# A change to a kernel

A Trainium2 kernel in Tile for eight cores. Each change is traced through the code before it is run; then its result is given, and at the end why.

## The kernel

This version passes the check below. Parts that the changes do not touch are left out, as marked.

~~~python
import math
from concourse import mybir
import concourse.bass as bass
BF = mybir.dt.bfloat16
F32 = mybir.dt.float32
ALU = mybir.AluOpType
ACT = mybir.ActivationFunctionType
GROUPS = [list(range(8))]
PW = 134
NA = 3
ON_ACT = (0, 1, 4, 6, 8, 11, 13)
CLAMP = 25.0
NEG = 9007199254740992.0
SYNC = mybir.DependencyInfo(mybir.DependencyClass.Sync, mybir.DependencyReason.DATA)
def input_shard_spec():
    return {"x": (("core_a", "core_b", "hbm"), None)}
def kernel(tc, ins, outs):
    nc = tc.nc
    V, S, G, T = nc.vector, nc.scalar, nc.gpsimd, nc.tensor
    adj, x = ins["adj"], ins["x"]
    fpool = tc.sbuf_pool(name="fl", bufs=1)
    with fpool as fp:
        flag = fp.tile([1, 1], mybir.dt.int32, name="flag")
        network(tc, ins, outs, False, flag)
        unsafe = nc.values_load_multi_w_load_instructions(flag[0:1, 0:1], min_val=0, max_val=1)[1][0]
        with tc.If(unsafe > 0):
            network(tc, ins, outs, True, flag)
def network(tc, ins, outs, safe, flag):
    nc = tc.nc
    V, S, G, T = nc.vector, nc.scalar, nc.gpsimd, nc.tensor
    adj, x = ins["adj"], ins["x"]
    with tc.sbuf_pool(name="sb", bufs=1) as sb, tc.sbuf_pool(name="wk", bufs=2) as wk, \
            tc.psum_pool(name="pacc", bufs=1) as pacc, tc.psum_pool(name="pm", bufs=4) as pm:
        def bank(dt=F32, n=512):
            return pm.tile([128, n], dt, name="bank")
        def acc4():
            return [pacc.tile([128, 512], F32, name=f"acc{i}") for i in range(4)]
        S.preload_act_table_set("natural_log_exp_and_others")
        x_own = sb.tile([128, 4, 128], BF, name="x_own")
        nc.scalar.dma_start(out=x_own[:], in_=x[:, :].rearrange("(p q) f -> p q f", q=4))
        w0 = sb.tile([128, 128], BF, name="w0")
        nc.scalar.dma_start(out=w0[:], in_=ins["L0_gnn_W"][:, :])
        al = sb.tile([128, 1], BF, name="al")
        nc.sync.dma_start(out=al[:], in_=ins["L0_gnn_alpha"][:].unsqueeze(0).broadcast_to((128, 1)))
        bb = sb.tile([128, 128], BF, name="bb")
# ... lines 46 to 51 left out
        ff0, ff1 = [sb.tile([128, 2, 128], BF, name=n) for n in ("ff0", "ff1")]
        w2 = sb.tile([128, 128], BF, name="w2")
        aw = sb.tile([128, 2, 2], BF, name="aw")
        a2 = sb.tile([128, 2], BF, name="a2")
        gb = sb.tile([128, 4], BF, name="gb")
        for c in range(8):
            t = sb.tile([128, 4, 512], BF, name=f"A{c}", tag=f"A{c}")
# ... lines 59 to 72 left out
        warm = sb.tile([128, 128], BF, name="warm")
        V.memset(warm[:], 0.0)
        def warm_up(n, rhs=None):
            p = bank(F32, 128)
            for i in range(n):
                T.matmul(p[:], warm[:], warm[:] if rhs is None else rhs, start=True, stop=True)
        warm_up(34)
        ident = sb.tile([128, 128], BF, name="ident")
        V.memset(ident[:], 0.0)
        G.affine_select(out=ident[:], in_=ident[:], pattern=[[-1, 128]], compare_op=ALU.not_equal, fill=1.0, base=0, channel_multiplier=1)
        cst = sb.tile([128, 6], F32, name="cst")
# ... lines 84 to 90 left out
        bad = sb.tile([128, 31], F32, name="bad")
        one_row = sb.tile([1, 128], BF, name="one_row")
        G.memset(one_row[:], 1.0)
        tiny_row = sb.tile([1, 129], BF, name="tiny_row")
        G.memset(tiny_row[:], 0.0)
        G.memset(tiny_row[:, 128:129], 1e-30)
        if safe:
            ident32 = sb.tile([128, 128], F32, name="ident32")
            V.tensor_copy(ident32[:], ident[:])
        def bc(t):
            return t.unsqueeze(2).broadcast_to((128, 4, 128))
        def stats(src, mv, q):
            st = wk.tile([128, 6], F32, name="st", bufs=4)
            V.bn_stats(st[:], src)
            V.bn_aggr(mv[:, q, :], st[:])
        def add_mean(out, a, b, sign, mean=None):
            t = wk.tile([128, 2], F32, name="rowsum", bufs=4)
            V.scalar_tensor_tensor(out=out, in0=a, scalar=1.0, in1=b, op0=ALU.mult, op1=ALU.add, accum_out=t[:, 0:1])
            mean = t[:, 1:2] if mean is None else mean
            V.tensor_scalar(out=mean, in0=t[:, 0:1], scalar1=sign / 128, scalar2=None, op0=ALU.mult)
            return mean
        def exchange(evs, emit):
            with tc.collective(replica_groups=GROUPS, shared_outs=[e[:] for e in evs], sems=len(evs)) as cc:
                incs = [cc.remote_dma_broadcast_einops(e[:], emit(i), remote_sem=cc.sems[i], repeat="R p f -> S p R f") for i, e in enumerate(evs)]
                for i, e in enumerate(evs):
                    cc.wait_inc(cc.sems[i], incs[i], acquire=[e[:]])
        def evset(name, w=PW, n=4):
            return [sb.tile([128, 8, w], BF, name=f"{name}{i}", tag=f"ev{w}_{i}", bufs=2 if w == PW else 1) for i in range(n)]
        def rsqrt(mvv, name, bias, scale=1.0):
            sd = wk.tile([128, 4], F32, name="sd")
            S.activation(out=sd[:], in_=mvv, func=ACT.Ln, bias=bias, scale=scale)
            rs = sb.tile([128, 4], F32, name=name)
            S.activation(out=rs[:], in_=sd[:], func=ACT.Exp, scale=-0.5)
            return rs
        g32 = sb.tile([128, 4], F32, name="g32")
        Lg = sb.tile([128, 128], BF, name="Lg")
        Lc = sb.tile([128, 128], BF, name="Lc")
        tmpw = sb.tile([128, 2, 128], F32, name="tmpw")
        C2 = sb.tile([128, 128], BF, name="C2")
        b1rep = sb.tile([128, 128], BF, name="b1rep")
        b2rep = sb.tile([128, 128], BF, name="b2rep")
# ... lines 132 to 134 left out
        nident = sb.tile([128, 128], BF, name="nident")
# ... lines 136 to 142 left out
        adjT = sb.tile([128, 32, 512], BF, name="adjT", tag="adjT")[:]
        maskP = sb.tile([128, 33, 512], BF, name="maskP")
# ... lines 145 to 147 left out
        def l0_mm(r, s, q):
            T.matmul(o0[q][:, 0:129], adjT[:, s * 8 + r, q * 128:(q + 1) * 128], ev0[s][:, r, 0:129], start=r == 0 and s == 0, stop=r == 7 and s == 3)
# ... lines 150 to 165 left out
        def l0_mask(r, lo=0, hi=4):
            by_r = [t.rearrange("p (s r) i -> p r s i", r=8)[:, r, lo:hi] for t in (maskT, adjT)]
            V.tensor_scalar(out=by_r[0], in0=by_r[1], scalar1=0.0, scalar2=None, op0=ALU.is_gt)
# ... lines 169 to 172 left out
        w0T = sb.tile([128, 128], BF, name="w0T")
        S.copy(w0T[:], p[:])
        al2 = sb.tile([128, 2], F32, name="al2")
        ab = sb.tile([128, 2, 128], F32, name="ab")
        al1e = sb.tile([128, 1], F32, name="al1e")
        ra = sb.tile([128, 2, 4], F32, name="ra")
        pay0 = sb.tile([128, 4, PW], BF, name="pay0")
        own0 = sb.tile([128, 4, PW], BF, name="own0")
        G.memset(pay0[:, :, 129:PW], 0.0)
        mv0 = sb.tile([128, 4, 2], F32, name="mv0")
        g0 = sb.tile([128, 4, 128], BF, name="g0")
        st0 = sb.tile([128, 4, 6], F32, name="st0")
# ... lines 185 to 193 left out
        V.tensor_scalar(out=ab[:, 0, :], in0=bb[:], scalar1=al2[:, 0:1], scalar2=None, op0=ALU.mult)
        V.tensor_copy(pay0[:, :, 128:129], al2[:, 0:1].unsqueeze(1).broadcast_to((128, 4, 1)))
        V.tensor_scalar(out=ra[:, 0, :], in0=rs0[:], scalar1=al2[:, 0:1], scalar2=None, op0=ALU.mult)
# ... lines 197 to 200 left out
        gT0 = sb.tile([128, 512], BF, name="gT0")
# ... lines 202 to 207 left out
        def emit0(q):
            last = V.scalar_tensor_tensor(out=pay0[:, q, 0:128], in0=pv0[:, q * 128:(q + 1) * 128], scalar=ra[:, 0, q:q + 1], in1=ab[:, 0, :], op0=ALU.mult, op1=ALU.add)
            if q == 3:
                for d in late:
                    tc.add_manual_dep(d.ins, last.ins.name, SYNC, reason="broadcast first")
            return pay0[:, q, :]
        exchange(ev0, emit0)
        l0_tr(0, (1,))
        V.tensor_scalar(out=al2[:, 1:2], in0=al2[:, 0:1], scalar1=-1.0, scalar2=1.0, op0=ALU.mult, op1=ALU.add)
        V.tensor_scalar(out=al1e[:], in0=al2[:, 1:2], scalar1=1e-30, scalar2=None, op0=ALU.add)
        V.tensor_scalar(out=ra[:, 1, :], in0=rs0[:], scalar1=al2[:, 1:2], scalar2=None, op0=ALU.mult)
        l0_tr(1)
        V.tensor_copy(own0[:, :, 128:129], al1e[:].unsqueeze(1).broadcast_to((128, 4, 1)))
        V.tensor_scalar(out=ab[:, 1, :], in0=bb[:], scalar1=al1e[:], scalar2=None, op0=ALU.mult)
        for q in range(4):
            V.scalar_tensor_tensor(out=own0[:, q, 0:128], in0=pv0[:, q * 128:(q + 1) * 128], scalar=ra[:, 1, q:q + 1], in1=ab[:, 1, :], op0=ALU.mult, op1=ALU.add)
        l0_tr(2)
        def tr(in_, name):
            p = bank(BF, 128)
            T.transpose(p[:], in_, ident[:])
            t = sb.tile([128, 128], BF, name=name)
            S.copy(t[:], p[:])
            return t
        Wp, ff1c, br1 = [sb.tile([128, 129], BF, name=f"Wp{k}") for k in range(2)], [], []
        for k in range(2):
            G.tensor_copy(Wp[k][:, 128:129], ident[:, 127:128])
        wc = sb.tile([128, 4], BF, name="wc")
        gbias = sb.tile([128, 2], F32, name="gbias")
        gsum = sb.tile([128, 2], F32, name="gsum")
        Rall = sb.tile([128, 2, 130], BF, name="Rall")
        Rs = [Rall[:, k, :] for k in range(2)]
        W2 = sb.tile([128, 130], BF, name="W2")
        G.tensor_copy(W2[:, 0:128], w2[:])
        fTs, fgs = [], []
        w2T = sb.tile([128, 128], BF, name="w2T")
        def weights_scores():
            p = bank(BF, 256)
            for k in range(2):
                T.transpose(p[:, k * 128:(k + 1) * 128], ff0[:, k, :], ident[:])
            S.copy(Rall[:, :, 0:128], p[:].rearrange("p (k n) -> p k n", k=2))
            p2 = bank(F32, 4)
            for k in range(2):
                T.matmul(p2[:, 2 * k:2 * k + 2], ff0[:, k, :], aw[:, k, :], start=True, stop=True)
            V.tensor_copy(Rall[:, :, 128:130], p2[:].rearrange("p (k n) -> p k n", k=2))
            yield
            p4 = bank(F32, 8)
            for k in range(2):
                T.matmul(p4[:, 2 * k:2 * k + 2], Lc[:], Rs[k][:, 128:130], start=True, stop=True)
                T.matmul(p4[:, 4 + 2 * k:6 + 2 * k], b1rep[:], Rs[k][:, 128:130], start=True, stop=True)
            V.tensor_copy(wc[:].rearrange("p (n k) -> p k n", k=2), p4[:, 0:4].rearrange("p (k n) -> p k n", n=2))
            V.tensor_reduce(out=gsum[:], in_=p4[:, 4:8].rearrange("p (k n) -> p k n", n=2), axis=mybir.AxisListType.X, op=ALU.add)
        def weights_values(part):
            for k in range(2 if part == 0 else 0):
                p = bank(BF, 128)
                T.transpose(p[:], ff1[:, k, :], ident[:])
                t = sb.tile([128, 128], BF, name=f"ff1T{k}")
                S.copy(t[:], p[:])
                fTs.append(t)
                fg = sb.tile([128, 128], BF, name=f"fg{k}")
                S.activation(out=fg[:], in_=p[:], func=ACT.Copy, scale=g32[:, 2:3])
                fgs.append(fg)
            for k in range(2 if part == 0 else 0):
                p = bank(F32, 128)
                T.matmul(p[:], Lg[:], Rs[k][:, 0:128], start=True, stop=True)
                S.copy(Wp[k][:, 0:128], p[:])
            if part == 0:
                p = bank(BF, 128)
                T.transpose(p[:], w2[:], ident[:])
                S.copy(w2T[:], p[:])
                return
            p = bank(F32, 2)
            T.matmul(p[:], w2T[:], a2[:], start=True, stop=True)
            S.copy(W2[:, 128:130], p[:])
            for k in range(2):
                p = bank(F32, 128)
                T.matmul(p[:], b2rep[:], fTs[k][:], start=True, stop=True)
                br = sb.tile([128, 128], F32, name=f"br{k}")
                S.activation(out=br[:], in_=p[:], func=ACT.Copy, scale=0.5, bias=0.5)
                br1.append(br)
                p = bank(F32, 128)
                T.matmul(p[:], C2[:], fgs[k][:], start=True, stop=True)
                fc = sb.tile([128, 128], BF, name=f"ff1c{k}")
                S.copy(fc[:], p[:])
                ff1c.append(fc)
        ws = weights_scores()
# ... lines 293 to 298 left out
        for r in range(3, 7):
# ... lines 300 to 306 left out
            if r == 6:
                for q in range(4):
                    T.matmul(o0[q][:, 0:129], ident[:], own0[:, q, 0:129], start=False, stop=False)
                l0_mask(7, 0, 2)
                next(ws, None)
            else:
                for q in range(4):
                    for s in range(4):
# ... lines 315 to 323 left out
        for r in range(8):
            t = sb.tile([128, 4, 512], BF, name=f"C{r}", tag=f"A{r}")
# ... lines 326 to 329 left out
        dinv = sb.tile([128, 4], F32, name="dinv")
        ones = sb.tile([128, 1], BF, name="ones")
        V.memset(ones[:], 1.0)
        xx = sb.tile([128, 2, 4, 128], F32, name="xx", tag="ev4_1")
        nx1 = xx[:, 0]
        mv1 = sb.tile([128, 4, 2], F32, name="mv1")
        g1 = sb.tile([128, 4, 128], BF, name="g1")
        gT1 = sb.tile([128, 512], BF, name="gT1")
        pd = bank(F32, 16)
        pdv = pd[:].rearrange("p (q n) -> p q n", n=4)
        sg = sb.tile([128, 2, 4], F32, name="sg")
        mg = sb.tile([128, 4], F32, name="mg")
# ... lines 342 to 344 left out
        st1 = sb.tile([128, 4, 6], F32, name="st1")
        pts = [o0[q][:].bitcast(BF) for q in range(4)]
        def x1_stage(stage, q):
            sl = slice(q * 128, (q + 1) * 128)
            if stage == 0:
                V.reciprocal(dinv[:, q:q + 1], o0[q][:, 128:129])
                t2s[q] = wk.tile([128, 128], F32, name="t2", bufs=4)
                S.activation(out=t2s[q][:], in_=o0[q][:, 0:128], func=ACT.Relu, scale=dinv[:, q:q + 1])
            elif stage == 1:
                rows[q] = wk.tile([128, 1], F32, name="rowsum", bufs=4)
# ... lines 355 to 366 left out
            elif stage == 7:
                junk = wk.tile([128, 128], BF, name="junk")
# ... lines 369 to 371 left out
        msave = sb.tile([128, 4, 128], BF, name="msave")
        mdiag = sb.tile([128, 4, 128], BF, name="mdiag")
# ... lines 374 to 383 left out
        wv = wk.tile([128, 4], F32, name="wv")
        mg2 = wk.tile([128, 4], F32, name="mg2")
        V.scalar_tensor_tensor(out=mg2[:], in0=sg[:, 0, :], scalar=-1.0 / 16384, in1=sg[:, 0, :], op0=ALU.mult, op1=ALU.mult)
        V.scalar_tensor_tensor(out=mg2[:], in0=mv1[:, :, 1], scalar=16384 * 1e-5, in1=mg2[:], op0=ALU.mult, op1=ALU.add)
        x1_stage(7, 3)
        V.scalar_tensor_tensor(out=wv[:], in0=sg[:, 1, :], scalar=1.0 / 128, in1=mg2[:], op0=ALU.mult, op1=ALU.add)
        V.tensor_scalar(out=mg[:], in0=sg[:, 0, :], scalar1=-1.0 / 128, scalar2=None, op0=ALU.mult)
        V.tensor_scalar(out=gbias[:], in0=gsum[:], scalar1=CLAMP, scalar2=-CLAMP, op0=ALU.min, op1=ALU.max)
        V.tensor_scalar(out=gbias[:], in0=gbias[:], scalar1=0.99, scalar2=None, op0=ALU.mult)
        r2 = rsqrt(wv[:], "r2", eps2)
        ds = sb.tile([128, 4, 4], F32, name="ds")
        V.tensor_tensor(out=ds[:], in0=pdv[:, :, 0:4], in1=r2[:].unsqueeze(2).broadcast_to((128, 4, 4)), op=ALU.mult)
        dsc = sb.tile([128, 4, 4], F32, name="dsc")
        V.tensor_scalar(out=dsc[:], in0=ds[:], scalar1=CLAMP, scalar2=-CLAMP, op0=ALU.min, op1=ALU.max)
        pay1 = sb.tile([128, 2, 4, PW], BF, name="pay1")
        dv = ds[:, :, 2:4].rearrange("p q k -> p k q").unsqueeze(3)
        Fp = sb.tile([128, 4, 2], F32, name="Fp")
        Gc = sb.tile([128, 2, 4], BF, name="Gc")
        S.activation(out=Fp[:], in_=dsc[:, :, 2:4], func=ACT.Exp, scale=0.01)
        S.activation(out=Gc[:, 0, :], in_=dsc[:, :, 0], func=ACT.Exp, scale=0.99, bias=gbias[:, 0:1])
        rF = sb.tile([128, 4, 2], F32, name="rF")
        V.tensor_tensor(out=rF[:], in0=Fp[:], in1=r2[:].unsqueeze(2).broadcast_to((128, 4, 2)), op=ALU.mult)
# ... lines 406 to 408 left out
        S.activation(out=pay1[:, :, :, 133:134], in_=dsc[:, :, 2:4].rearrange("p q k -> p k q").unsqueeze(3), func=ACT.Exp, scale=0.99)
        S.activation(out=pay1[:, :, :, 127:128], in_=Fp[:].rearrange("p q k -> p k q").unsqueeze(3), func=ACT.Copy)
        S.activation(out=Gc[:, 1, :], in_=dsc[:, :, 1], func=ACT.Exp, scale=0.99, bias=gbias[:, 1:2])
        ev1 = [evset("ev1a"), evset("ev1b")]
        def emit1(i):
            k, q = i // 4, i % 4
            last = (V if k == 0 else G).tensor_scalar(out=pay1[:, k, q, 0:127], in0=g1[:, q, 0:127], scalar1=mg[:, q:q + 1], scalar2=rF[:, q, k:k + 1], op0=ALU.add, op1=ALU.mult)
            if i == 7:
                for d in c_late:
                    tc.add_manual_dep(d.ins, last.ins.name, SYNC, reason="broadcast first")
            return pay1[:, k, q, :]
        exchange(ev1[0] + ev1[1], emit1)
        V.scalar_tensor_tensor(out=bad[:, 0:2], in0=gsum[:], scalar=0.99, in1=gbias[:], op0=ALU.mult, op1=ALU.not_equal)
        V.tensor_tensor(out=bad[:, 2:18], in0=ds[:].rearrange("p q n -> p (q n)"), in1=dsc[:].rearrange("p q n -> p (q n)"), op=ALU.not_equal)
        Gk = []
        for k in range(2):
# ... lines 425 to 427 left out
            g = sb.tile([128, 512], BF, name=f"G{k}")
# ... lines 429 to 434 left out
        h1 = sb.tile([128, 4, 128], BF, name="h1")
        x1m = xx[:, 1]
        G.tensor_scalar(out=x1m, in0=nx1, scalar1=-1.0, scalar2=-1.0, op0=ALU.mult, op1=ALU.add)
        if not safe:
            TPa = sb.tile([128, 32, 512], BF, name="TPa", tag="adjT")
            TPb = sb.tile([128, 32, 512], BF, name="TPb")
            slots = [t[:, 4 * i:4 * i + 4, :] for t in (TPa, TPb) for i in range(8)]
        def steps(H, ev, sl, mm, total):
            count = [0]
            def group_mask(i):
                return maskT[:, i * 4:i * 4 + 4, :]
            def col(i, j):
                return ev[i // 2][:, 4 * (i % 2) + j, 132:134].bitcast(F32)
            def premask(i):
                V.tensor_tensor(out=sl[i], in0=H[:].unsqueeze(1).broadcast_to((128, 4, 512)), in1=group_mask(i), op=ALU.mult)
            def prehalf(x):
                i, j = x // 2, 2 * (x % 2)
                V.tensor_tensor(out=sl[i][:, j:j + 2, :], in0=H[:].unsqueeze(1).broadcast_to((128, 2, 512)), in1=group_mask(i)[:, j:j + 2, :], op=ALU.mult)
            def part(e, x, n):
                i, j = x // 4, x % 4
                e.tensor_tensor(out=sl[i][:, j:j + n, :], in0=sl[i][:, j:j + n, :], in1=group_mask(i)[:, j:j + n, :], op=ALU.mult)
            def scale1(i, j):
                V.tensor_scalar(out=sl[i][:, j, :], in0=H[:], scalar1=col(i, j), scalar2=1.0, op0=ALU.mult, op1=ALU.max)
            def scale(i):
                for j in range(4):
                    scale1(i, j)
            def relu1(i, j, pre):
                S.activation(out=sl[i][:, j, :], in_=sl[i][:, j, :] if pre else H[:], func=ACT.Relu, scale=col(i, j), bias=m1)
            def relu(i, pre):
                for j in range(4):
                    relu1(i, j, pre)
            def mask(e, i):
                e.tensor_tensor(out=sl[i], in0=sl[i], in1=group_mask(i), op=ALU.mult)
            def dve(i):
                scale(i)
                mask(V, i)
            def mult1(i, j, tiles):
                t = 4 * i + j
                mm(tiles[:, j, :], ev[t // 8], t, count[0] == 0, count[0] == total - 1)
                count[0] += 1
            def mult(i, tiles):
                for j in range(4):
                    mult1(i, j, tiles)
            return {"pm": premask, "ts": scale, "dv": dve, "ra": lambda i: relu(i, True), "rb": lambda i: relu(i, False),
                    "gm": lambda i: mask(G, i), "gh": lambda x: part(G, 2 * x, 2), "mh": lambda x: part(V, 2 * x, 2), "g1": lambda x: part(G, x, 1), "m1": lambda x: part(V, x, 1),
                    "t1": lambda x: scale1(x // 4, x % 4), "p": lambda x: mult1(x // 4, x % 4, sl[x // 4]), "m": lambda x: mult1(x // 4, x % 4, group_mask(x // 4)),
                    "r1": lambda x: relu1(x // 4, x % 4, True), "ph": prehalf, "M": lambda i: mult(i, group_mask(i)), "P": lambda i: mult(i, sl[i])}
        def safe_tiles(s_col, gsum_col, ev, alpha):
            def rows(col, name):
                hl = wk.tile([128, 2, 4], BF, name="hl")
                V.tensor_copy(hl[:, 0, :], col)
                V.tensor_tensor(out=hl[:, 1, :], in0=col, in1=hl[:, 0, :], op=ALU.subtract)
                pr = bank()
                for q in range(4):
                    for h in range(2):
                        T.matmul(pr[:, q * 128:(q + 1) * 128], hl[:, h, q:q + 1].broadcast_to((128, 128)), ident[:], start=h == 0, stop=h == 1)
                out = wk.tile([128, 512], F32, name=name, bufs=1)
                V.tensor_copy(out[:], pr[:])
                return out
            sf = wk.tile([128, 4], F32, name="sf")
            if gsum_col is None:
                V.tensor_copy(sf[:], s_col)
            else:
                V.tensor_scalar(out=sf[:], in0=s_col, scalar1=gsum_col, scalar2=None, op0=ALU.add)
            srow = rows(sf[:], "srow")
            dd = wk.tile([128, 2, 32], F32, name="dd")
            for s in range(4):
                V.tensor_tensor(out=dd[:, 0, s * 8:s * 8 + 8], in0=ev[s][:, :, 129], in1=ev[s][:, :, 130], op=ALU.add)
            V.tensor_scalar(out=dd[:, 1, :], in0=dd[:, 0, :], scalar1=CLAMP, scalar2=-CLAMP, op0=ALU.min, op1=ALU.max)
            V.tensor_scalar(out=dd[:, 1, :], in0=dd[:, 1, :], scalar1=-alpha, scalar2=None, op0=ALU.mult)
            def logits(t):
                e = wk.tile([128, 512], F32, name="sf_e")
                V.tensor_scalar(out=e[:], in0=srow[:], scalar1=dd[:, 0, t:t + 1], scalar2=None, op0=ALU.add)
                V.scalar_tensor_tensor(out=e[:], in0=e[:], scalar=alpha, in1=e[:], op0=ALU.mult, op1=ALU.max)
                V.tensor_tensor(out=e[:], in0=e[:], in1=maskT[:, t, :], op=ALU.mult)
                n = wk.tile([128, 512], F32, name="sf_n")
                V.tensor_scalar(out=n[:], in0=maskT[:, t, :], scalar1=NEG, scalar2=-NEG, op0=ALU.mult, op1=ALU.add)
                V.tensor_tensor(out=e[:], in0=e[:], in1=n[:], op=ALU.add)
                return e
            m = wk.tile([128, 512], F32, name="sf_m", bufs=1)
# ... lines 515 to 517 left out
            mx = wk.tile([128, 4], F32, name="sf_mx")
# ... lines 519 to 523 left out
            for t in range(32):
                e = logits(t)
                V.tensor_tensor(out=e[:], in0=e[:], in1=mrow[:], op=ALU.subtract)
                V.tensor_scalar(out=e[:], in0=e[:], scalar1=-200.0, scalar2=None, op0=ALU.max)
                P = wk.tile([128, 512], BF, name="sf_P")
                S.activation(out=P[:], in_=e[:], func=ACT.Exp, bias=dd[:, 1, t:t + 1])
                yield P[:], ev[t // 8], t, t == 31
        def column_degrees(q):
            if q == 0:
                cdeg.append(o1[0][:, 0:4])
            for r in range(8):
                for s in range(4):
                    T.matmul(cdeg[0][:, q:q + 1], Cv[r][:, s, q, :], ones[:], start=r == 0 and s == 0, stop=r == 7 and s == 3)
        def column_inverse():
            cz = sb.tile([128, 4], F32, name="cz")
            V.tensor_scalar(out=cz[:], in0=cdeg[0], scalar1=0.0, scalar2=None, op0=ALU.is_equal)
            V.tensor_tensor(out=ci[:], in0=cdeg[0], in1=cz[:], op=ALU.add)
            V.reciprocal(ci[:], ci[:])
            V.tensor_tensor(out=ci[:], in0=ci[:], in1=cz[:], op=ALU.subtract)
        cdeg = []
        ci = sb.tile([128, 4], F32, name="ci")
        o1 = acc4()
        mv2 = sb.tile([128, 4, 2], F32, name="mv2")
        g2 = sb.tile([128, 4, 128], BF, name="g2")
        nx2 = sb.tile([128, 4, 128], F32, name="nx2")
        x1y = sb.tile([128, 4, 128], F32, name="x1y")
        yys = sb.tile([128, 2, 4, 128], F32, name="yys", tag="ev4_0")
        gT2 = sb.tile([128, 512], BF, name="gT2")
        turns = [o1[2 + h][:].bitcast(BF) for h in range(2)]
        def l1_mm(k):
            def mm(tile, ev, t, first, last):
                T.matmul(o1[k][:], ev[:, t % 8, 0:128], tile, start=first, stop=last)
            return mm
        def post(k):
            ob = sb.tile([128, 512], BF, name=f"ob{k}")
            att = sb.tile([128, 4, 128], BF, name=f"att{k}")
            aT = sb.tile([128, 512], BF, name=f"aT{k}")
            rz = sb.tile([128, 4], F32, name=f"rz{k}")
            mva = sb.tile([128, 4, 2], F32, name=f"mva{k}")
            sta = sb.tile([128, 4, 6], F32, name=f"sta{k}")
            sda = sb.tile([128, 4], F32, name=f"sda{k}")
            ra1 = sb.tile([128, 4], F32, name=f"ra1_{k}")
            yy = yys[:, k]
            P = {}
            def part(name, q):
                if (name, q // 2) not in P:
                    P[name, q // 2] = bank(F32, 258)
                return P[name, q // 2][:, (q % 2) * 129:(q % 2) * 129 + 129]
            def sl(q):
                return slice(q * 128, (q + 1) * 128)
            def values(q):
                S.copy(ob[:, sl(q)], o1[k][:, sl(q)])
                T.matmul(part("pp", q), ob[:, sl(q)], Wp[k][:], start=True, stop=True)
            def residual(q):
                pq = part("pp", q)
                V.scalar_tensor_tensor(out=att[:, q, :], in0=pq[:, 0:128], scalar=rz[:, q:q + 1], in1=h1[:, q, :], op0=ALU.mult, op1=ALU.add)
            def recip(q):
                V.reciprocal(rz[:, q:q + 1], part("pp", q)[:, 128:129])
            def bn(q):
                V.bn_stats(sta[:, q, :], att[:, q, :])
            def aggr(q):
                V.bn_aggr(mva[:, q, :], sta[:, q, :])
            def turn(q):
                if k == 0 and q >= 2:
                    P["t", q] = bank(BF, 512)[:]
                else:
                    P["t", q] = turns[q % 2]
                T.transpose(P["t", q][:, sl(q)], att[:, q, :], ident[:])
            def turned(q):
                S.copy(aT[:, sl(q)], P["t", q][:, sl(q)])
                T.matmul(part("pf", q)[:, 0:128], aT[:, sl(q)], ff1c[k][:], start=True, stop=True)
            def variance(q):
                h = slice(q, q + 2)
                S.activation(out=sda[:, h], in_=mva[:, h, 1], func=ACT.Ln, bias=eps4, scale=4.0)
                S.activation(out=ra1[:, h], in_=sda[:, h], func=ACT.Exp, scale=-0.5)
            def elu(q):
                V.scalar_tensor_tensor(out=yy[:, q, :], in0=part("pf", q)[:, 0:128], scalar=ra1[:, q:q + 1], in1=br1[k][:], op0=ALU.mult, op1=ALU.add)
                e = wk.tile([128, 128], F32, name="e", bufs=4)
                S.activation(out=e[:], in_=yy[:, q, :], func=ACT.Exp, bias=melu, scale=2.0)
                P["e", q] = e
            def elu2(q):
                V.scalar_tensor_tensor(out=yy[:, q, :], in0=P["e", q][:], scalar=0.5, in1=yy[:, q, :], op0=ALU.min, op1=ALU.max)
            def add(q):
                if k == 0:
                    G.tensor_tensor(out=x1y[:, q, :], in0=yy[:, q, :], in1=x1m[:, q, :], op=ALU.add)
                else:
                    V.scalar_tensor_tensor(out=nx2[:, q, :], in0=yy[:, q, :], scalar=-1.0, in1=x1y[:, q, :], op0=ALU.mult, op1=ALU.subtract, accum_out=sum2[:, q:q + 1])
            def gate(q):
                S.activation(out=g2[:, q, :], in_=nx2[:, q, :], func=ACT.Relu, scale=-128.0, bias=sum2[:, q:q + 1])
            return {"val": values, "res": residual, "turn": turn, "turned": turned, "var": variance, "elu": elu, "elu2": elu2, "add": add, "rz": recip, "bn": bn, "ag": aggr, "gt": gate}
        def h1_all(_):
            for q in range(4):
                V.tensor_scalar(out=h1[:, q, :], in0=g1[:, q, :], scalar1=rs1[:, q:q + 1], scalar2=None, op0=ALU.mult)
        pv = []
        def l2_square(q):
            junk = wk.tile([128, 128], BF, name="junk")
            if q < 2:
                S.activation(out=junk[:], in_=nx2[:, q, :], func=ACT.Square, scale=128.0 ** 0.5, accum_out=sq2[:, q:q + 1])
            else:
                V.scalar_tensor_tensor(out=junk[:], in0=nx2[:, q, :], scalar=128.0, in1=nx2[:, q, :], op0=ALU.mult, op1=ALU.mult, accum_out=sq2[:, q:q + 1])
        def l2_var(_):
            V.tensor_tensor(out=vr2[:], in0=sum2[:], in1=sum2[:], op=ALU.mult)
            V.tensor_tensor(out=vr2[:], in0=sq2[:], in1=vr2[:], op=ALU.subtract)
            V.tensor_scalar(out=vr2[:], in0=vr2[:], scalar1=0.0, scalar2=None, op0=ALU.max)
        def l2_turn(q):
            if not pv:
                pv.extend([None] + [bank(F32, 260) for _ in range(2)])
            T.transpose(turns[q % 2][:, q * 128:(q + 1) * 128], g2[:, q, :], ident[:])
        def l2_turned(q):
            sl = slice(q * 128, (q + 1) * 128)
            S.copy(gT2[:, sl], turns[q % 2][:, sl])
            T.matmul(pv[1 + q // 2][:, (q % 2) * 130:(q % 2) * 130 + 130], gT2[:, sl], W2[:], start=True, stop=True)
        sq2 = sb.tile([128, 4], F32, name="sq2")
        vr2 = sb.tile([128, 4], F32, name="vr2")
        sum2 = sb.tile([128, 4], F32, name="sum2")
        common = {"h1": h1_all, "wv": weights_values, "cd": column_degrees, "ci": lambda _: column_inverse(), "sx": l2_square, "vx": l2_var, "t2": l2_turn, "u2": l2_turned}
        def run(program, table):
            for item in program.split():
                name, k, i = item.split(":")
                (common[name] if name in common else table[int(k)][name])(int(i))
        tail = ("elu:0:0 elu:0:1 elu2:0:0 elu:0:2 elu2:0:1 elu:0:3 elu2:0:2 elu2:0:3 add:0:0 add:0:1 add:0:2 add:0:3 "
                "val:1:0 val:1:1 val:1:2 val:1:3 cd:0:0 rz:1:0 rz:1:1 res:1:0 res:1:1 turn:1:0 turn:1:1 rz:1:2 rz:1:3 bn:1:0 bn:1:1 res:1:2 res:1:3 ag:1:0 ag:1:1 "
                "turned:1:0 turned:1:1 turn:1:2 turn:1:3 cd:0:1 bn:1:2 bn:1:3 var:1:0 ag:1:2 ag:1:3 turned:1:2 turned:1:3 var:1:2 cd:0:2 cd:0:3 elu:1:0 elu:1:1 "
                "elu:1:2 elu:1:3 elu2:1:0 elu2:1:1 add:1:0 add:1:1 gt:1:0 gt:1:1 t2:0:0 t2:0:1 elu2:1:2 elu2:1:3 add:1:2 add:1:3 gt:1:2 gt:1:3 "
                "u2:0:0 u2:0:1 t2:0:2 t2:0:3 u2:0:2 u2:0:3 sx:0:0 sx:0:1 sx:0:2 sx:0:3 vx:0:0 ci:0:0")
        post0 = post(0)
        if safe:
            weights_values(0)
            weights_values(1)
            h1_all(0)
            for k in range(2):
                for tile, ev, t, last in safe_tiles(ds[:, :, k], gsum[:, k:k + 1], ev1[k], 0.01):
                    l1_mm(k)(tile, ev, t, t == 0, last)
                if k == 0:
                    for n in ("val", "rz", "res", "bn", "ag"):
                        for q in range(4):
                            post0[n](q)
                    for q in range(4):
                        post0["turn"](q)
                        post0["turned"](q)
                    post0["var"](0)
                    post0["var"](2)
            run(tail, [post0, post(1)])
        else:
            order = tc.manual_schedule(engines={mybir.EngineType.DVE, mybir.EngineType.Activation, mybir.EngineType.PE, mybir.EngineType.Pool})
            order.__enter__()
            table = [{**steps(Gk[k], ev1[k], slots[8 * k:8 * k + 8], l1_mm(k), 4 * (11 if k == 0 else 12)), **(post0 if k == 0 else {})} for k in range(2)]
            run("pm:0:2 ts:0:1 gm:0:1 rb:0:0 M:0:0 gm:0:0 pm:0:4 M:0:2 ra:0:2 M:0:4 M:1:0 dv:0:5 wv:0:0 P:0:5 M:1:2 ra:0:4 ts:0:3 P:0:1 gm:0:3 P:0:2 pm:1:0 dv:0:6 "
                "P:0:4 P:0:6 ra:1:0 dv:0:7 P:0:0 ts:1:1 gm:1:1 pm:1:2 P:0:7 wv:0:1 rb:1:5 gm:1:5 M:1:5 P:0:3 dv:1:3 h1:0:0 pm:1:4 M:1:4 P:1:0 "
                "val:0:0 val:0:1 val:0:2 val:0:3 ts:1:6 gh:1:12 g1:1:26 ra:1:2 ra:1:4 P:1:3 rz:0:0 rz:0:1 res:0:0 res:0:1 rz:0:2 rz:0:3 res:0:2 res:0:3 P:1:1 "
                "bn:0:0 bn:0:1 bn:0:2 bn:0:3 ag:0:0 ag:0:1 ag:0:2 ag:0:3 turn:0:0 turn:0:1 turn:0:2 turn:0:3 ts:1:7 mh:1:14 mh:1:15 m1:1:27 P:1:2 P:1:5 p:1:16 p:1:17 p:1:28 p:1:29 "
                "turned:0:0 turned:0:1 turned:0:2 turned:0:3 p:1:18 p:1:24 p:1:25 p:1:30 p:1:31 p:1:19 p:1:27 p:1:26 var:0:0 var:0:2", table)
            table[1].update(post(1))
            run(tail, table)
            order.__exit__(None, None, None)
        G.tensor_scalar(out=mown, in0=msave[:], scalar1=-1.0, scalar2=1.0, op0=ALU.mult, op1=ALU.add)
        o2 = acc4()
        for q in range(4):
            T.matmul(o2[q][:, 0:129], one_row[:], tiny_row[:], start=True, stop=False)
        warm_up(8, g2[:, 3, :])
        rs2 = rsqrt(vr2[:], "rs2", epsg)
        ds2 = sb.tile([128, 4, 2], F32, name="ds2")
        for hq in range(2):
            V.tensor_tensor(out=ds2[:, 2 * hq:2 * hq + 2, :], in0=pv[1 + hq][:].rearrange("p (q n) -> p q n", n=130)[:, :, 128:130],
                            in1=rs2[:, 2 * hq:2 * hq + 2].unsqueeze(2).broadcast_to((128, 2, 2)), op=ALU.mult)
        dsc2 = sb.tile([128, 4, 2], F32, name="dsc2")
        V.tensor_scalar(out=dsc2[:], in0=ds2[:], scalar1=CLAMP, scalar2=-CLAMP, op0=ALU.min, op1=ALU.max)
        pay2 = sb.tile([128, 4, PW], BF, name="pay2")
        G.memset(pay2[:, :, 131:133], 0.0)
        G.tensor_copy(pay2[:, :, 129:130], ds2[:, :, 1:2])
        G.tensor_tensor(out=pay2[:, :, 130:131], in0=ds2[:, :, 1:2], in1=pay2[:, :, 129:130], op=ALU.subtract)
        Fp2 = sb.tile([128, 4], F32, name="Fp2")
        S.activation(out=Fp2[:], in_=dsc2[:, :, 1], func=ACT.Exp, scale=0.2)
        rF2 = sb.tile([128, 4], F32, name="rF2")
        V.tensor_tensor(out=rF2[:], in0=Fp2[:], in1=rs2[:], op=ALU.mult)
        S.activation(out=pay2[:, :, 133:134], in_=dsc2[:, :, 1:2], func=ACT.Exp, scale=0.8)
        S.activation(out=pay2[:, :, 128:129], in_=Fp2[:].unsqueeze(2), func=ACT.Copy)
        Gc2 = sb.tile([128, 4], BF, name="Gc2")
        S.activation(out=Gc2[:], in_=dsc2[:, :, 0], func=ACT.Exp, scale=0.8)
        ev2 = evset("ev2")
        def emit2(q):
            V.tensor_scalar(out=pay2[:, q, 0:128], in0=pv[1 + q // 2][:, (q % 2) * 130:(q % 2) * 130 + 128], scalar1=rF2[:, q:q + 1], scalar2=None, op0=ALU.mult)
            return pay2[:, q, :]
        exchange(ev2, emit2)
        V.tensor_tensor(out=bad[:, 18:26], in0=ds2[:].rearrange("p q n -> p (q n)"), in1=dsc2[:].rearrange("p q n -> p (q n)"), op=ALU.not_equal)
        ps = bank()
        for q in range(4):
            T.matmul(ps[:, q * 128:(q + 1) * 128], Gc2[:, q:q + 1].broadcast_to((128, 128)), ident[:], start=True, stop=True)
        G2 = sb.tile([128, 512], BF, name="G2")
        S.copy(G2[:], ps[:])
        def l2_mm(tile, ev, t, first, last):
            for q in range(4):
                T.matmul(o2[q][:, 0:129], tile[:, q * 128:(q + 1) * 128], ev[:, t % 8, 0:129], start=False, stop=last)
        pay3 = sb.tile([128, 4, PW], BF, name="pay3")
        G.memset(pay3[:, :, 128:PW], 0.0)
# ... lines 719 to 721 left out
        if safe:
            for tile, ev, t, last in safe_tiles(ds2[:, :, 0], None, ev2, 0.2):
                l2_mm(tile, ev, t, False, last)
        else:
            warm_up(16)
            run("pm:0:2 ts:0:1 gm:0:1 rb:0:0 M:0:0 gh:0:0 gh:0:1 pm:0:4 M:0:2 ra:0:2 dv:0:3 M:0:4 m:0:24 m:0:25 ph:0:12 P:0:3 P:0:1 ra:0:4 dv:0:5 P:0:2 p:0:0 p:0:1 r1:0:24 r1:0:25 P:0:5 P:0:4 "
                "t1:0:26 t1:0:27 mh:0:13 ts:0:7 mh:0:14 mh:0:15 p:0:24 p:0:2 p:0:3 p:0:26 p:0:27 p:0:25 p:0:28 p:0:29 p:0:30 p:0:31", [steps(G2, ev2, slots[0:8], l2_mm, 46)])
        x3 = sb.tile([128, 4, 128], F32, name="x3")
        mv3 = sb.tile([128, 4, 2], F32, name="mv3")
        g3 = sb.tile([128, 4, 128], BF, name="g3")
        rz2 = sb.tile([128, 4], F32, name="rz2")
        rl = sb.tile([128, 4, 128], F32, name="rl")
        st3 = sb.tile([128, 4, 6], F32, name="st3")
        sd3 = sb.tile([128, 4], F32, name="sd3")
        rs3 = sb.tile([128, 4], F32, name="rs3")
        warm_up(28)
        def l3_stage(stage, q):
            if stage == 0:
                V.reciprocal(rz2[:, q:q + 1], o2[q][:, 128:129])
                S.activation(out=rl[:, q, :], in_=o2[q][:, 0:128], func=ACT.Relu, scale=rz2[:, q:q + 1])
            elif stage == 1:
                V.tensor_tensor(out=x3[:, q, :], in0=rl[:, q, :], in1=nx2[:, q, :], op=ALU.subtract)
            elif stage == 2:
                V.bn_stats(st3[:, q, :], x3[:, q, :])
            elif stage == 3:
                V.bn_aggr(mv3[:, q, :], st3[:, q, :])
            elif stage == 4:
                h = slice(q, q + (2 if q == 2 else 1))
                S.activation(out=sd3[:, h], in_=mv3[:, h, 1], func=ACT.Ln, bias=eps)
                S.activation(out=rs3[:, h], in_=sd3[:, h], func=ACT.Exp, scale=-0.5)
            elif stage == 5:
                V.tensor_scalar(out=g3[:, q, :], in0=x3[:, q, :], scalar1=mv3[:, q, 0:1], scalar2=0.0, op0=ALU.subtract, op1=ALU.max)
            elif stage == 6:
                S.activation(out=pay3[:, q, 0:128], in_=g3[:, q, :], func=ACT.Copy, scale=rs3[:, q:q + 1])
        for stage, q in [(0, 0), (0, 1), (0, 2), (0, 3), (1, 0), (1, 1), (2, 0), (3, 0), (4, 0), (2, 1), (5, 0), (3, 1), (6, 0), (4, 1), (1, 2), (5, 1), (6, 1), (1, 3),
                         (2, 2), (2, 3), (3, 2), (3, 3), (4, 2), (5, 2), (5, 3), (6, 2), (6, 3)]:
            l3_stage(stage, q)
            if (stage, q) == (5, 0):
                warm_up(12, g3[:, 0, :])
        V.tensor_scalar(out=bad[:, 26:30], in0=rz2[:], scalar1=1e20, scalar2=None, op0=ALU.is_gt)
        V.tensor_reduce(out=bad[:, 30:31], in_=bad[:, 0:30], axis=mybir.AxisListType.X, op=ALU.max)
        V.tensor_copy(pay3[:, 3, 129:130], bad[:, 30:31])
        exchange(ev3, lambda q: pay3[:, q, :])
        o3 = acc4()
        def l3_mm(s, q):
            for r in range(8):
                T.matmul(o3[q][:, 0:128], Cv[r][:, s, q, :], ev3[s][:, r, 0:128], start=s == 0 and r == 0, stop=s == 3 and r == 7)
        pay4 = sb.tile([128, 4, 128], BF, name="pay4")
        ev4 = [sb.tile([128, 2, 4, 128], F32, name=f"ev4{h}", tag=f"ev4_{h}")[:].rearrange("p a b c -> p (a b c)").bitcast(BF).rearrange("p (r q f) -> p r q f", r=8, q=2) for h in range(2)]
        ev4q = [ev4[q // 2][:, :, q % 2, :] for q in range(4)]
        oview = outs[0].rearrange("(r p h q) f -> h p r (q f)", r=8, h=2, q=2)
        def emit4(q):
            V.scalar_tensor_tensor(out=pay4[:, q, :], in0=o3[q][:, 0:128], scalar=ci[:, q:q + 1], in1=x3[:, q, :], op0=ALU.mult, op1=ALU.add)
            return pay4[:, q, :]
        for q in (0, 2):
# ... lines 777 to 780 left out
        for h in range(2):
            with tc.collective(replica_groups=GROUPS, shared_outs=[ev4[h]], sems=1) as cc:
# ... lines 783 to 785 left out
                cc.wait_inc(cc.sems[0], incs, acquire=[ev4[h]])
            (nc.sync if h == 0 else nc.scalar).dma_start(out=oview[h], in_=ev4[h].rearrange("p r q f -> p r (q f)"))
        if not safe:
            badc = wk.tile([128, 1], BF, name="badc")
            V.tensor_reduce(out=badc[:], in_=ev3[3][:, :, 129], axis=mybir.AxisListType.X, op=ALU.max)
            pb = bank(BF, 128)
            T.transpose(pb[0:1, :], badc[:], ident[:])
            V.tensor_reduce(out=flag[:], in_=pb[0:1, :], axis=mybir.AxisListType.X, op=ALU.max)
~~~

## The check

Each version is built for the chip and then run in the instruction-level simulator with its race detector on. The run must end, and the outputs must be finite and agree with the reference within bounds. A version can fail by a data race, a semaphore race, a deadlock, NaN or inf, wrong values, a read of memory that it has not written, or a refusal by the build. The simulator fills memory that was never written with NaN and refuses most reads of bytes that still belong to an earlier tile. Tile gives a tile its slot at its first write; tiles of one tag take their slots in the order in which the code first writes them, while other ready work may be reordered; a deadlock over slots is found when the kernel is built.

## Change 1, to the kernel above

~~~diff
--- before.py
+++ after.py
@@ -270,10 +270,11 @@
                 p = bank(F32, 128)
                 T.matmul(p[:], Lg[:], Rs[k][:, 0:128], start=True, stop=True)
                 S.copy(Wp[k][:, 0:128], p[:])
-            if part == 0:
+            if part == 2:
                 p = bank(BF, 128)
                 T.transpose(p[:], w2[:], ident[:])
                 S.copy(w2T[:], p[:])
+            if part != 1:
                 return
             p = bank(F32, 2)
             T.matmul(p[:], w2T[:], a2[:], start=True, stop=True)
@@ -528,16 +529,17 @@
                 P = wk.tile([128, 512], BF, name="sf_P")
                 S.activation(out=P[:], in_=e[:], func=ACT.Exp, bias=dd[:, 1, t:t + 1])
                 yield P[:], ev[t // 8], t, t == 31
-        def column_degrees(q):
-            if q == 0:
+        def column_degrees(x):
+            q = x // 2
+            if x == 0:
                 cdeg.append(o1[0][:, 0:4])
-            for r in range(8):
+            for r in range(4 * (x % 2), 4 * (x % 2) + 4):
                 for s in range(4):
                     T.matmul(cdeg[0][:, q:q + 1], Cv[r][:, s, q, :], ones[:], start=r == 0 and s == 0, stop=r == 7 and s == 3)
         def column_inverse():
             cz = sb.tile([128, 4], F32, name="cz")
-            V.tensor_scalar(out=cz[:], in0=cdeg[0], scalar1=0.0, scalar2=None, op0=ALU.is_equal)
-            V.tensor_tensor(out=ci[:], in0=cdeg[0], in1=cz[:], op=ALU.add)
+            V.tensor_scalar(out=cz[:], in0=degree[:], scalar1=0.0, scalar2=None, op0=ALU.is_equal)
+            V.tensor_tensor(out=ci[:], in0=degree[:], in1=cz[:], op=ALU.add)
             V.reciprocal(ci[:], ci[:])
             V.tensor_tensor(out=ci[:], in0=ci[:], in1=cz[:], op=ALU.subtract)
         cdeg = []
@@ -616,39 +618,42 @@
                 V.tensor_scalar(out=h1[:, q, :], in0=g1[:, q, :], scalar1=rs1[:, q:q + 1], scalar2=None, op0=ALU.mult)
         pv = []
         def l2_square(q):
-            junk = wk.tile([128, 128], BF, name="junk")
-            if q < 2:
+            if q == 0:
+                V.scalar_tensor_tensor(out=ns2[:], in0=sum2[:], scalar=-1.0, in1=sum2[:], op0=ALU.mult, op1=ALU.mult)
+                junk = wk.tile([128, 128], BF, name="junk")
                 S.activation(out=junk[:], in_=nx2[:, q, :], func=ACT.Square, scale=128.0 ** 0.5, accum_out=sq2[:, q:q + 1])
             else:
+                junk = wk.tile([128, 128], BF, name="junkv")
                 V.scalar_tensor_tensor(out=junk[:], in0=nx2[:, q, :], scalar=128.0, in1=nx2[:, q, :], op0=ALU.mult, op1=ALU.mult, accum_out=sq2[:, q:q + 1])
         def l2_var(_):
-            V.tensor_tensor(out=vr2[:], in0=sum2[:], in1=sum2[:], op=ALU.mult)
-            V.tensor_tensor(out=vr2[:], in0=sq2[:], in1=vr2[:], op=ALU.subtract)
+            V.tensor_tensor(out=vr2[:], in0=sq2[:], in1=ns2[:], op=ALU.add)
             V.tensor_scalar(out=vr2[:], in0=vr2[:], scalar1=0.0, scalar2=None, op0=ALU.max)
         def l2_turn(q):
             if not pv:
                 pv.extend([None] + [bank(F32, 260) for _ in range(2)])
-            T.transpose(turns[q % 2][:, q * 128:(q + 1) * 128], g2[:, q, :], ident[:])
+            T.transpose(turns[q // 2][:, q * 128:(q + 1) * 128], g2[:, q, :], ident[:])
         def l2_turned(q):
             sl = slice(q * 128, (q + 1) * 128)
-            S.copy(gT2[:, sl], turns[q % 2][:, sl])
+            (V.tensor_copy if q < 2 else S.copy)(gT2[:, sl], turns[q // 2][:, sl])
             T.matmul(pv[1 + q // 2][:, (q % 2) * 130:(q % 2) * 130 + 130], gT2[:, sl], W2[:], start=True, stop=True)
         sq2 = sb.tile([128, 4], F32, name="sq2")
+        ns2 = sb.tile([128, 4], F32, name="ns2")
         vr2 = sb.tile([128, 4], F32, name="vr2")
         sum2 = sb.tile([128, 4], F32, name="sum2")
-        common = {"h1": h1_all, "wv": weights_values, "cd": column_degrees, "ci": lambda _: column_inverse(), "sx": l2_square, "vx": l2_var, "t2": l2_turn, "u2": l2_turned}
+        common = {"h1": h1_all, "wv": weights_values, "cd": column_degrees, "wu": lambda n: warm_up(n), "sx": l2_square, "vx": l2_var, "t2": l2_turn, "u2": l2_turned}
         def run(program, table):
             for item in program.split():
                 name, k, i = item.split(":")
                 (common[name] if name in common else table[int(k)][name])(int(i))
         tail = ("elu:0:0 elu:0:1 elu2:0:0 elu:0:2 elu2:0:1 elu:0:3 elu2:0:2 elu2:0:3 add:0:0 add:0:1 add:0:2 add:0:3 "
-                "val:1:0 val:1:1 val:1:2 val:1:3 cd:0:0 rz:1:0 rz:1:1 res:1:0 res:1:1 turn:1:0 turn:1:1 rz:1:2 rz:1:3 bn:1:0 bn:1:1 res:1:2 res:1:3 ag:1:0 ag:1:1 "
-                "turned:1:0 turned:1:1 turn:1:2 turn:1:3 cd:0:1 bn:1:2 bn:1:3 var:1:0 ag:1:2 ag:1:3 turned:1:2 turned:1:3 var:1:2 cd:0:2 cd:0:3 elu:1:0 elu:1:1 "
-                "elu:1:2 elu:1:3 elu2:1:0 elu2:1:1 add:1:0 add:1:1 gt:1:0 gt:1:1 t2:0:0 t2:0:1 elu2:1:2 elu2:1:3 add:1:2 add:1:3 gt:1:2 gt:1:3 "
-                "u2:0:0 u2:0:1 t2:0:2 t2:0:3 u2:0:2 u2:0:3 sx:0:0 sx:0:1 sx:0:2 sx:0:3 vx:0:0 ci:0:0")
+                "val:1:0 val:1:1 val:1:2 val:1:3 cd:0:0 rz:1:0 rz:1:1 res:1:0 res:1:1 turn:1:0 turn:1:1 cd:0:1 rz:1:2 rz:1:3 bn:1:0 bn:1:1 res:1:2 res:1:3 ag:1:0 ag:1:1 "
+                "turned:1:0 turned:1:1 turn:1:2 turn:1:3 cd:0:2 bn:1:2 bn:1:3 var:1:0 ag:1:2 ag:1:3 turned:1:2 turned:1:3 var:1:2 cd:0:3 wu:0:14 elu:1:0 elu:1:1 "
+                "elu:1:2 elu:1:3 elu2:1:0 elu2:1:1 add:1:0 add:1:1 gt:1:0 gt:1:1 t2:0:0 t2:0:1 elu2:1:2 elu2:1:3 add:1:2 add:1:3 gt:1:2 gt:1:3 t2:0:2 t2:0:3 "
+                "u2:0:0 u2:0:1 sx:0:0 u2:0:2 u2:0:3 sx:0:1 sx:0:2 sx:0:3 vx:0:0 cd:0:4 cd:0:5 cd:0:6 cd:0:7 wu:0:18")
         post0 = post(0)
         if safe:
             weights_values(0)
+            weights_values(2)
             weights_values(1)
             h1_all(0)
             for k in range(2):
@@ -668,19 +673,16 @@
             order = tc.manual_schedule(engines={mybir.EngineType.DVE, mybir.EngineType.Activation, mybir.EngineType.PE, mybir.EngineType.Pool})
             order.__enter__()
             table = [{**steps(Gk[k], ev1[k], slots[8 * k:8 * k + 8], l1_mm(k), 4 * (11 if k == 0 else 12)), **(post0 if k == 0 else {})} for k in range(2)]
-            run("pm:0:2 ts:0:1 gm:0:1 rb:0:0 M:0:0 gm:0:0 pm:0:4 M:0:2 ra:0:2 M:0:4 M:1:0 dv:0:5 wv:0:0 P:0:5 M:1:2 ra:0:4 ts:0:3 P:0:1 gm:0:3 P:0:2 pm:1:0 dv:0:6 "
-                "P:0:4 P:0:6 ra:1:0 dv:0:7 P:0:0 ts:1:1 gm:1:1 pm:1:2 P:0:7 wv:0:1 rb:1:5 gm:1:5 M:1:5 P:0:3 dv:1:3 h1:0:0 pm:1:4 M:1:4 P:1:0 "
-                "val:0:0 val:0:1 val:0:2 val:0:3 ts:1:6 gh:1:12 g1:1:26 ra:1:2 ra:1:4 P:1:3 rz:0:0 rz:0:1 res:0:0 res:0:1 rz:0:2 rz:0:3 res:0:2 res:0:3 P:1:1 "
+            run("pm:0:2 ts:0:1 gm:0:1 rb:0:0 M:0:0 gm:0:0 pm:0:4 M:0:2 ra:0:2 M:0:4 M:1:0 dv:0:5 P:0:5 M:1:2 ra:0:4 wv:0:0 ts:0:3 P:0:1 gm:0:3 P:0:2 pm:1:0 dv:0:6 "
+                "P:0:4 P:0:6 ra:1:0 wv:0:2 dv:0:7 P:0:0 ts:1:1 gm:1:1 pm:1:2 P:0:7 rb:1:5 gm:1:5 M:1:5 ra:1:2 P:0:3 dv:1:3 h1:0:0 pm:1:4 M:1:4 P:1:0 "
+                "val:0:0 val:0:1 val:0:2 val:0:3 wv:0:1 ts:1:6 gh:1:12 g1:1:26 ra:1:4 P:1:3 rz:0:0 rz:0:1 res:0:0 res:0:1 rz:0:2 rz:0:3 res:0:2 res:0:3 P:1:1 "
                 "bn:0:0 bn:0:1 bn:0:2 bn:0:3 ag:0:0 ag:0:1 ag:0:2 ag:0:3 turn:0:0 turn:0:1 turn:0:2 turn:0:3 ts:1:7 mh:1:14 mh:1:15 m1:1:27 P:1:2 P:1:5 p:1:16 p:1:17 p:1:28 p:1:29 "
                 "turned:0:0 turned:0:1 turned:0:2 turned:0:3 p:1:18 p:1:24 p:1:25 p:1:30 p:1:31 p:1:19 p:1:27 p:1:26 var:0:0 var:0:2", table)
             table[1].update(post(1))
             run(tail, table)
             order.__exit__(None, None, None)
         G.tensor_scalar(out=mown, in0=msave[:], scalar1=-1.0, scalar2=1.0, op0=ALU.mult, op1=ALU.add)
-        o2 = acc4()
-        for q in range(4):
-            T.matmul(o2[q][:, 0:129], one_row[:], tiny_row[:], start=True, stop=False)
-        warm_up(8, g2[:, 3, :])
+        o2 = []
         rs2 = rsqrt(vr2[:], "rs2", epsg)
         ds2 = sb.tile([128, 4, 2], F32, name="ds2")
         for hq in range(2):
@@ -688,6 +690,11 @@
                             in1=rs2[:, 2 * hq:2 * hq + 2].unsqueeze(2).broadcast_to((128, 2, 2)), op=ALU.mult)
         dsc2 = sb.tile([128, 4, 2], F32, name="dsc2")
         V.tensor_scalar(out=dsc2[:], in0=ds2[:], scalar1=CLAMP, scalar2=-CLAMP, op0=ALU.min, op1=ALU.max)
+        degree = sb.tile([128, 4], F32, name="degree")
+        V.tensor_copy(degree[:], cdeg[0])
+        o2.extend(acc4())
+        for q in range(4):
+            T.matmul(o2[q][:, 0:129], one_row[:], tiny_row[:], start=True, stop=False)
         pay2 = sb.tile([128, 4, PW], BF, name="pay2")
         G.memset(pay2[:, :, 131:133], 0.0)
         G.tensor_copy(pay2[:, :, 129:130], ds2[:, :, 1:2])
@@ -696,16 +703,15 @@
         S.activation(out=Fp2[:], in_=dsc2[:, :, 1], func=ACT.Exp, scale=0.2)
         rF2 = sb.tile([128, 4], F32, name="rF2")
         V.tensor_tensor(out=rF2[:], in0=Fp2[:], in1=rs2[:], op=ALU.mult)
+        Gc2 = sb.tile([128, 4], BF, name="Gc2")
+        S.activation(out=Gc2[:], in_=dsc2[:, :, 0], func=ACT.Exp, scale=0.8)
         S.activation(out=pay2[:, :, 133:134], in_=dsc2[:, :, 1:2], func=ACT.Exp, scale=0.8)
         S.activation(out=pay2[:, :, 128:129], in_=Fp2[:].unsqueeze(2), func=ACT.Copy)
-        Gc2 = sb.tile([128, 4], BF, name="Gc2")
-        S.activation(out=Gc2[:], in_=dsc2[:, :, 0], func=ACT.Exp, scale=0.8)
         ev2 = evset("ev2")
         def emit2(q):
             V.tensor_scalar(out=pay2[:, q, 0:128], in0=pv[1 + q // 2][:, (q % 2) * 130:(q % 2) * 130 + 128], scalar1=rF2[:, q:q + 1], scalar2=None, op0=ALU.mult)
             return pay2[:, q, :]
         exchange(ev2, emit2)
-        V.tensor_tensor(out=bad[:, 18:26], in0=ds2[:].rearrange("p q n -> p (q n)"), in1=dsc2[:].rearrange("p q n -> p (q n)"), op=ALU.not_equal)
         ps = bank()
         for q in range(4):
             T.matmul(ps[:, q * 128:(q + 1) * 128], Gc2[:, q:q + 1].broadcast_to((128, 128)), ident[:], start=True, stop=True)
@@ -726,6 +732,8 @@
             warm_up(16)
             run("pm:0:2 ts:0:1 gm:0:1 rb:0:0 M:0:0 gh:0:0 gh:0:1 pm:0:4 M:0:2 ra:0:2 dv:0:3 M:0:4 m:0:24 m:0:25 ph:0:12 P:0:3 P:0:1 ra:0:4 dv:0:5 P:0:2 p:0:0 p:0:1 r1:0:24 r1:0:25 P:0:5 P:0:4 "
                 "t1:0:26 t1:0:27 mh:0:13 ts:0:7 mh:0:14 mh:0:15 p:0:24 p:0:2 p:0:3 p:0:26 p:0:27 p:0:25 p:0:28 p:0:29 p:0:30 p:0:31", [steps(G2, ev2, slots[0:8], l2_mm, 46)])
+        V.tensor_tensor(out=bad[:, 18:26], in0=ds2[:].rearrange("p q n -> p (q n)"), in1=dsc2[:].rearrange("p q n -> p (q n)"), op=ALU.not_equal)
+        column_inverse()
         x3 = sb.tile([128, 4, 128], F32, name="x3")
         mv3 = sb.tile([128, 4, 2], F32, name="mv3")
         g3 = sb.tile([128, 4, 128], BF, name="g3")
~~~

### Trace

1. Hunks in order.
 - `weights_values`: the `w2T` transpose moves from part 0 to a new part 2, using one "bank" tile.
 - `column_degrees(x)`: each of the four groups in `o1[0][:, 0:4]` splits in two.
 - `column_inverse` reads `degree`, not `cdeg[0]`.
 - `l2_square`, `l2_var`: new `ns2` [128,4] F32, new tag "junkv", q=1 moves from ScalarE to VectorE.
 - `l2_turn`, `l2_turned`: `turns[q // 2]`; q=0,1 are copied by VectorE.
 - `common` and `tail`: "ci" leaves, "wu" enters, order changes. The safe path calls `weights_values(2)`.
 - Main program: wv:0:0, wv:0:1 and ra:1:2 move, and wv:0:2 is new.
 - `o2` starts as an empty list, filled after a copy of `cdeg[0]` to `degree`; `warm_up(8, g2[:, 3, :])` goes.
 - `Gc2` moves up; the `bad[:, 18:26]` compare and `column_inverse()` move after layer 2's products.

2. `weights_values`. Part 0 now runs both k loops and returns through `if part != 1`. Part 2 skips the loops (`range(2 if part == 0 else 0)`), writes `w2T`, returns. Part 1 reads `w2T`, `fTs`, `fgs`. The calls come as wv:0:0, wv:0:2, wv:0:1; the safe path calls 0, 2, 1. First readers: val:0:0 reads `Wp[0]`, after wv:0:0. turned:0:0 reads `ff1c[0]`, after wv:0:1. elu:0:0 reads `br1[0]`, in the tail. u2 reads `W2[:, 128:130]`, written by part 1. Every producer precedes its reader in code.

3. Can the bank tag (4 slots) lock up now that wv:0:1 runs between val:0 and res:0? val:0:0..3 hold two banks, pp0 and pp1, until res:0:1 and res:0:3. Part 1 takes five banks one after another, each freed by an S.copy or S.activation in the same block. From a free pool the other two slots serve all five. In strict rotation, wv:0:0 takes s0..s3, wv:0:2 s0, pp s1 and s2, then part 1 takes s3, s0 and s1, so its third bank would wait for res:0:1. That VectorE instruction follows ts:1:6, rz:0:0, rz:0:1, res:0:0, whose inputs are the val:0 matmuls and `h1`, all ahead of the stalled matmul on TensorE. VectorE waits for no ScalarE result of part 1 there. Either way the wait is met, so there is no cycle.

4. Counts. Group 0 products: M0, M2, M4, P5, P1, P2, P4, P6, P0, P7, P3 are 11 items, 44 tiles, total 4*11. Group 1: four M (0,2,5,4) 16, five P (0,3,1,2,5) 20, p over 16-19, 24-27, 28-31 12; sum 48 = 4*12. First and stop flags land right. ra:1:2 now stands after pm:1:2, which writes `sl[2]`, and before P:1:2. ScalarE waits there only for VectorE's pm:1:2 and arrived `ev1` data, and VectorE's path to pm:1:2 needs nothing later on ScalarE.

5. Split degree groups. x=0: q=0, r=0..3, start at r=0,s=0, stop never. x=1: r=4..7, start False, stop at r=7,s=3. x=4: q=2 start; x=7: q=3 r=4..7 stop. The Trainium skill's PSUM page says a `first_mm` clears the bits of the whole bank on the written quadrants, so could another write to `o1[0]` fall between x=0 and x=1? Between cd:0:0 and cd:0:1 TensorE gets turn:1:0 and turn:1:1, into `o1[2]`, `o1[3]`. Other products go to pp banks. q=1 starts at x=2, after x=1. Between cd:0:3 and cd:0:4 come wu, t2 and u2, into a fresh bank, `turns` and `pv`. The q=0 and q=1 sums are data that a later clear leaves alone. All eight x values appear, in order, so the sums stay right.

6. Is `o1[0]` free at cd:0:0? `val:0:q` copied it to `ob` earlier, and l1 products of k=1 go to `o1[1]`. Does it live until read? `V.tensor_copy(degree[:], cdeg[0])` precedes `o2.extend(acc4())`, and `o2[0]`'s first write is the `tiny_row` matmul after it. The single slot of acc0 therefore passes on after that copy; the later reads in `column_inverse` use `degree`. Outside `column_inverse()`, `ci` is read only in `emit4`, after `column_inverse()`, on both paths. `degree` is bound before the call, so the closure resolves.

7. `ns2` is (sum2 * -1) * sum2. sx:0:0 stands after add:1:3, so all four `sum2` columns exist. `vr2` = sq2 + ns2 = sq2 - sum2², then max 0: the same value. `sq2` columns: 0 by ScalarE, 1 to 3 by VectorE with scalar 128.0, equal to Square with scale sqrt(128). All columns precede vx. The "junkv" tag adds 2*256 bytes per partition, `ns2` and `degree` 32 each. Lines with tiles are left out, so a total cannot be formed; growth is small.

8. Turns. q=0,1 go to `o1[2]` at bf16 columns 0 and 128; q=2,3 to `o1[3]` at 256 and 384, inside 1024. Could t2:0:2 overwrite something unread? The earlier content of `turns` is the turn:1 blocks, copied out by turned:1:3 before elu:1. The reader is switched to `turns[q // 2]` too. VectorE reading bf16 from PSUM into SBUF bf16 is legal by the PSUM page's access table. VectorE copies from `o1[2]` and ScalarE from `o1[3]`, so the copies touch different banks; TensorE's writes there precede both, and Tile orders same-bank pairs.

9. Engine order in the tail's end. TensorE: t2:0..3 need gt:1:0..3; then u2 products, cd 4..7, wu. VectorE: add:1:3, copies of u2:0 and u2:1, ns2, sx:1..3, vx. ScalarE: gt:1:3, Square, copies of u2:2 and u2:3. Each arrow points backward, so no hang. Banks there: `wu:0:14` finds the pp banks of k=1 released by res:1:3 while pf holds two; `pv` is first written at u2, after the elu reads; `wu:0:18` makes three live, and `ps` the fourth at most.

10. `warm_up` writes results nobody reads, from the memset `warm`. Moving `Gc2` alters only ScalarE order; its readers, the `ps` matmuls, come later. The compare into `bad[:, 18:26]` still precedes the reduce over `bad[:, 0:30]`, and `ds2`, `dsc2` are single tiles not reused. `l2_mm` and `l3_stage` index `o2` after it holds four.

11. The left-out parts (among them l0 stages, parts of safe_tiles and x1_stage) hold no line the diff changes. No fault was found. The riskiest access is the late read of `cdeg[0]` against reuse of acc0, closed by the `degree` copy before `o2.extend(acc4())`; next is part 1 running while pp banks are held, closed in step 3. The forecast is a pass.

Verdict before the run: it passes the check (chance of passing: 88 in 100).

### Result

The version passed the check.

## Why change 1 passed

A near version deadlocked:

~~~text
concourse.bass_interp.DeadlockException: Deadlock detected!
Tile acc0_4613 (needed by I-4617, InstMatmult from kernel.py::687) is waiting for a slot of tag 'acc0' (without tag= or offset=, a tile's tag is its name) of pool 'pacc' (bufs=1); all of that tag's slots are held by acc0_2843.
Tile sf_P_5025 (needed by I-5026, InstActivation from kernel.py::530) is waiting for a slot of tag 'sf_P' (without tag= or offset=, a tile's tag is its name) of pool 'wk' (bufs=2); all of that tag's slots are held by sf_P_4995, sf_P_5010.
[cut]
~~~

From that version to this one:

~~~diff
--- before.py
+++ after.py
@@ -539,6 +539,6 @@
         def column_inverse():
             cz = sb.tile([128, 4], F32, name="cz")
-            V.tensor_scalar(out=cz[:], in0=cdeg[0], scalar1=0.0, scalar2=None, op0=ALU.is_equal)
-            V.tensor_tensor(out=ci[:], in0=cdeg[0], in1=cz[:], op=ALU.add)
+            V.tensor_scalar(out=cz[:], in0=degree[:], scalar1=0.0, scalar2=None, op0=ALU.is_equal)
+            V.tensor_tensor(out=ci[:], in0=degree[:], in1=cz[:], op=ALU.add)
             V.reciprocal(ci[:], ci[:])
             V.tensor_tensor(out=ci[:], in0=ci[:], in1=cz[:], op=ALU.subtract)
@@ -650,5 +650,5 @@
                 "turned:1:0 turned:1:1 turn:1:2 turn:1:3 cd:0:2 bn:1:2 bn:1:3 var:1:0 ag:1:2 ag:1:3 turned:1:2 turned:1:3 var:1:2 cd:0:3 wu:0:14 elu:1:0 elu:1:1 "
                 "elu:1:2 elu:1:3 elu2:1:0 elu2:1:1 add:1:0 add:1:1 gt:1:0 gt:1:1 t2:0:0 t2:0:1 elu2:1:2 elu2:1:3 add:1:2 add:1:3 gt:1:2 gt:1:3 t2:0:2 t2:0:3 "
-                "u2:0:0 u2:0:1 sx:0:0 u2:0:2 u2:0:3 sx:0:1 sx:0:2 sx:0:3 vx:0:0 cd:0:4 wu:0:6 cd:0:5 wu:0:6 cd:0:6 wu:0:6 cd:0:7")
+                "u2:0:0 u2:0:1 sx:0:0 u2:0:2 u2:0:3 sx:0:1 sx:0:2 sx:0:3 vx:0:0 cd:0:4 cd:0:5 cd:0:6 cd:0:7 wu:0:18")
         post0 = post(0)
         if safe:
@@ -683,8 +683,5 @@
             order.__exit__(None, None, None)
         G.tensor_scalar(out=mown, in0=msave[:], scalar1=-1.0, scalar2=1.0, op0=ALU.mult, op1=ALU.add)
-        o2 = acc4()
-        for q in range(4):
-            T.matmul(o2[q][:, 0:129], one_row[:], tiny_row[:], start=True, stop=False)
-        warm_up(8, g2[:, 3, :])
+        o2 = []
         rs2 = rsqrt(vr2[:], "rs2", epsg)
         ds2 = sb.tile([128, 4, 2], F32, name="ds2")
@@ -694,4 +691,9 @@
         dsc2 = sb.tile([128, 4, 2], F32, name="dsc2")
         V.tensor_scalar(out=dsc2[:], in0=ds2[:], scalar1=CLAMP, scalar2=-CLAMP, op0=ALU.min, op1=ALU.max)
+        degree = sb.tile([128, 4], F32, name="degree")
+        V.tensor_copy(degree[:], cdeg[0])
+        o2.extend(acc4())
+        for q in range(4):
+            T.matmul(o2[q][:, 0:129], one_row[:], tiny_row[:], start=True, stop=False)
         pay2 = sb.tile([128, 4, PW], BF, name="pay2")
         G.memset(pay2[:, :, 131:133], 0.0)
~~~

Slot reuse of `acc0` was the easiest place to break. `cdeg[0]` is `o1[0][:, 0:4]`, a tile of tag `acc0` with one slot, and `column_inverse()` now runs after the layer 2 products. Those products need `o2[0]`, the next `acc0` tile. `V.tensor_copy(degree[:], cdeg[0])` stands before `o2.extend(acc4())` and the `tiny_row` matmuls. It is the last read of the old tile, so the slot passes on, and the late `column_inverse()` reads only `degree`.

In the near version `column_inverse` read `cdeg[0]`, while `o2 = acc4()` and the `tiny_row` matmuls came earlier. The message says the same: `acc0_4613`, needed by I-4617, waits for the slot held by `acc0_2843`. Line 687 of the near version is the `tiny_row` matmul, so the waiting tile is `o2[0]`; the `acc0` tile written just before it in the code is `o1[0]`. `sf_P_5025`, needed by I-5026, waits on two `sf_P` tiles, whose readers are likely the `l2_mm` matmuls that accumulate into `o2`. The cut message does not show the link that kept the late read from running.

The deciding rule: a tile gets its slot at its first write, only when the earlier holder's last access is done. The rules stated under "The check" and the message give it. In the passing kernel before the change, `ci:0:0` ended the tail, ahead of `o2 = acc4()`.

On a chip. No chip run of this version is shown, and a pass in the simulator leaves that open.

The trace in hindsight. Step 6 decided it: it names the `degree` copy ahead of `o2.extend(acc4())`, the lines whose absence deadlocked the near version. Two slips. In step 5, "Other products go to pp banks" is wrong: the pp products of `val:1` all stand before `cd:0:0`, and the other products between `cd:0:0` and `cd:0:3` are those of `turned:1`, into pf banks; these too are not `o1[0]`, so its conclusion holds. In step 3: "ts:1:6, rz:0:0, rz:0:1, res:0:0, whose inputs are the val:0 matmuls and `h1`". `ts:1:6` reads `Gk[1]` and `ev1[1]`, and `res:0:0` also reads `rz`; neither comes from part 1, so the closure stands. Recounts agree: 44 and 48 products, five banks in part 1, eight `cd` items. Step 3's rotation of slots is an assumption about allocation; the pass settles that the build found no slot cycle there. Step 6's "`ci` is read only in `emit4`", meant outside `column_inverse()`, can be checked for the printed lines only; step 11 names the left-out lines as untouched.

To carry over. When a read of a PSUM tile is moved later, check whether a tile of the same single-slot tag is first written before that read in the code; if so, and the read cannot be reordered ahead of that first write, the build can deadlock over the slot: copy the old data out ahead of that first write, as here, or keep the read ahead of it, as before the change.
